# A change to a kernel

A Trainium2 kernel in Tile for eight cores. Each change is traced through the code before it is run; then its result is given, and at the end why.

## The inputs

From the reference program:

~~~python
kernel_name = 'mk_adj_resnorm_d2_adj_64_6da680'
def setup_float32(seed: int = 0):
    np.random.seed(seed)
    _w = jnp.asarray
    def _rec_inputs():
        import jax
        import jax.numpy as jnp
        _gk = jax.random.key(0)
        x = -9.806e-05 + 1 * jax.random.normal(jax.random.fold_in(_gk, 1), (4096, 64), jnp.float32)
        _a = jax.random.bernoulli(jax.random.fold_in(_gk, 2), 0.00390625, (4096, 4096))
        _af = _a.astype(jnp.float32)
        adj = _af
        return x, adj
    x, adj = _rec_inputs()
    def _L0_gnn_setup():
        import jax, jax.numpy as jnp
        import numpy as np
        N, D_IN, D_OUT = (8192, 64, 64)
        MAX_NEIGH = 100
        DECAY = 0.5
        key = jax.random.key(0)
        k1, k2, k3, k4 = jax.random.split(key, 4)
        stdv = 1.0 / np.sqrt(D_OUT)
        inputs = {'input': jax.random.normal(k1, (N, D_IN), dtype=jnp.float32), 'adj': jax.random.randint(k2, (N, N), 0, 2).astype(jnp.float32), 'weight': jax.random.uniform(k3, (D_IN, D_OUT), minval=-stdv, maxval=stdv, dtype=jnp.float32), 'bias': jax.random.uniform(k4, (D_OUT,), minval=-stdv, maxval=stdv, dtype=jnp.float32)}
        return inputs
    _L0_gnn_all = _L0_gnn_setup()
    _L0_gnn_in = {k: v for k, v in _L0_gnn_all.items() if k in ('weight', 'bias', )}
    del _L0_gnn_all
    def _L1_gnn_setup():
        import jax, jax.numpy as jnp
        import numpy as np
        N, D_IN, D_OUT = (16384, 64, 64)
        AVG_DEG = 32.0
        L2_EPS = 1e-12
        key = jax.random.key(0)
        kx, ka, kw, kb = jax.random.split(key, 4)
        X = jax.random.normal(kx, (N, D_IN), dtype=jnp.float32)
        adj = (jax.random.uniform(ka, (N, N)) < AVG_DEG / N).astype(jnp.float32)
        bound = 1.0 / np.sqrt(2 * D_IN)
        W = jax.random.uniform(kw, (2 * D_IN, D_OUT), dtype=jnp.float32, minval=-bound, maxval=bound)
        b = jax.random.uniform(kb, (D_OUT,), dtype=jnp.float32, minval=-bound, maxval=bound)
        return {'X': X, 'adj': adj, 'W': W, 'b': b}
    _L1_gnn_all = _L1_gnn_setup()
    _L1_gnn_in = {k: v for k, v in _L1_gnn_all.items() if k in ('W', 'b', )}
    del _L1_gnn_all
    return {
        "x": x,
        "adj": adj,
        "L0_gnn_weight": _L0_gnn_in["weight"],
        "L0_gnn_bias": _L0_gnn_in["bias"],
        "L1_gnn_W": _L1_gnn_in["W"],
        "L1_gnn_b": _L1_gnn_in["b"],
    }
def setup_inputs():
    return {k: jnp.asarray(v).astype(jnp.bfloat16) for k, v in setup_float32(0).items()}
~~~

## The kernel

This version passes the check below.

~~~python
from contextlib import ExitStack
import concourse.bass as bass
from concourse import mybir
def input_shard_spec():
    rows = ("core_a", "core_b", "hbm")
    return {"adj": (rows, None)}
ORDER = """
T0a T0b EV0a T1 EV0b M0 T2 EV1/A TOT0/P EV2/A M1 T3 CS0 TOT1/V EV3/A CB0 CS1 T4 CB1 M2 CT1 EV4/A M3 TOT2/P
T5 TOT3/V CT0 EV5/V RL1 T7 RL0 CS2 M4 EV7/A T6 CB2 TOT4/P M5 CT3 p0r EV6/A M7 T8 W1_1 TOT7/P W1_0 CT2 RL3 M6
T9 EV8/A TOT5/V p0/P TOT6/V p0pe F0_1 CS4 EV9/A M8 CS6 T10 CB4 W1_3 RL2 F0_0 CT5 CB6 EV10/A TOT8/V W0_0/P
T11 M9 p1a W0_1/V CT6 RL5 W1_2 TOT9/P p1ac T12 EV11/A F0_3 M10 CT7 F0_2 RL6 TOT10/P p1bm M11 T13 W1_5 p1b
RL7 CT4 TOT11/V W0_3/P W0_2/V CS8 EV12/A W1_7 CS10 F0_5 WX0 WX1 CB8 RL4 W1_6 W0_5/P T14 CB10 EV13/A M12 CT8
F0_6 TOT12/P CT9 W1_4 RL8 M13 T15 F0_4 RL9 TOT13/V CT10 W0_4/P p0c F0_7 CT11 W0_6/V EV14/A W1_8 CS12 W0_7/P
CS13 W1_9 WX4 CB12 EV15/A WX2 M14 WX3 F0_9 WX5 TOT14/P F0_8 WX6 RL10 WX7 CB13 DG0 M15 AG0 AG1 W1_10 RL11
W0_8/P HP0 HP1 TOT15/V CT12 F0_10 SQ0 CT13 SQ1 W1_11 W0_9/P RL12 LY0 CS14 LY1 CS15 DG4 RL13 CB14 W1_12 CT14
BC0 W0_10/P CB15 LX0 F0_12 XT0 CT15 F0_11 RL14 W1_13 WX8 W0_12/P W0_11/V DGC LX1 WX9 RL15 F0_13 WX10 W1_14
WX11 W0_13/P W1_15 L0_0 AG2 L0_1 F0_14 L0_2 L0_3 L0_4 F0_15 HP2 WX12 W0_14/V SQ2 WX13 W0_15/V XC0 WX14 LY2
WX15 LX2 BC1 L0_5 AG3 L0_6 L0_7 HP3 L1_0 XT1 SQ3 XT2 L1_1 L1_2 XC2 L1_3 LY3 L1_4 L1_5 L1_6 LX3 BC2 OW0 L1_7
XT3 OT0 L2_0 L2_1 XC3 L2_2 XC1 L2_3 L2_4 L2_5 OW1 L2_6 L2_7 OT1 DEG OP1 L3_0 OP0 L3_1 L3_2 OWN0 L3_3 L3_4
L3_5 OWN1 L3_6 L3_7
""".split()
def kernel(tc, ins, outs):
    nc = tc.nc
    BF, F32, I16 = mybir.dt.bfloat16, mybir.dt.float32, mybir.dt.int16
    AF, OP = mybir.ActivationFunctionType, mybir.AluOpType
    P, G, C, D = 128, 4, 16, 64
    W_SCALE = 2.0 ** 28
    MAX_NEIGH = 100
    x, adj, out = ins["x"], ins["adj"], outs[0]
    w0, b0, w1, b1 = ins["L0_gnn_weight"], ins["L0_gnn_bias"], ins["L1_gnn_W"], ins["L1_gnn_b"]
    NQ, E = 4, 66
    ET = mybir.EngineType
    with (
        tc.sbuf_pool(name="const", bufs=1) as cp,
        tc.sbuf_pool(name="big", bufs=1) as bp,
        tc.sbuf_pool(name="mt", bufs=16) as mp,
        tc.sbuf_pool(name="wt", bufs=16) as wp,
        tc.sbuf_pool(name="fb", bufs=8) as fp,
        tc.sbuf_pool(name="small", bufs=16) as sp,
        tc.psum_pool(name="ptr", bufs=2) as ptr,
        tc.psum_pool(name="pcnt", bufs=2) as pcnt,
        tc.psum_pool(name="pagg", bufs=2) as pagg,
        tc.psum_pool(name="pcs", bufs=2) as pcs,
        tc.manual_schedule(engines={ET.PE, ET.Activation, ET.DVE, ET.Pool, ET.SP}),
        ExitStack() as stack,
    ):
        adj_v = adj[:, :].rearrange("(h p b) j -> h b p j", h=2, p=P, b=2)
        steps = [(g, q) for g in range(G) for q in reversed(range(NQ))]
        NS = len(steps)
        a_nat = [bp.tile([P, 4, P, 2], BF, name=f"a_nat{n}") for n in range(NS)]
        def load_adj(n):
            g, q = steps[n]
            parts = 2 if n == 0 else 1
            w = 4 // parts
            for k in range(parts):
                nc.sync.dma_start(out=a_nat[n][:, k * w:(k + 1) * w].rearrange("p c q b -> p (c q b)"),
                                  in_=adj_v[g // 2, g % 2][:, q * 1024 + k * w * 256:q * 1024 + (k + 1) * w * 256])
        xs = bp.tile([P, C, 2, D], BF, name="xs")
        w0s = cp.tile([P, D], BF, name="w0s")
        w1tb = cp.tile([P, 3, D], BF, name="w1tb")
        nc.vector.memset(w1tb[D:P], 0.0)
        b0r = cp.tile([P, D], BF, name="b0r")
        b1bc = cp.tile([P, D], BF, name="b1bc")
        xv = x[:, :].rearrange("(c p b) d -> p c (b d)", p=P, b=2)
        def load_xs(q):
            nc.sync.dma_start(out=xs[:, q * 4:q * 4 + 4].rearrange("p c b d -> p c (b d)"), in_=xv[:, q * 4:q * 4 + 4, :])
        eps_ln = cp.tile([P, 1], F32, name="eps_ln")
        nc.vector.memset(eps_ln[:], 1e-5)
        act_warm = cp.tile([P, 1], F32, name="act_warm")
        nc.scalar.activation(out=act_warm[:], in_=eps_ln[:], func=AF.Abs_reciprocal_sqrt)
        for n in range(10):
            load_adj(n)
        pid = nc.sync.partition_id()
        xown = cp.tile([P, G, D], BF, name="xown")
        for h in range(2):
            nc.sync.dma_start(out=w0s[h * D:(h + 1) * D, :], in_=w0[:, :])
        nc.sync.dma_start(out=b0r[D:P, :], in_=b0[:].unsqueeze(0).broadcast_to([D, D]))
        nc.sync.dma_start(out=w1tb[0:D, 0:3:2, :], in_=w1[:, :].rearrange("(h k) d -> k h d", h=2))
        nc.sync.dma_start(
            out=xown[:].rearrange("p (h b) d -> p h (b d)", h=2),
            in_=x[bass.ds(pid * (G * P), G * P), :].rearrange("(h p b) d -> p h (b d)", p=P, b=2))
        for n in range(10, NS):
            if n < 14:
                load_xs(13 - n)
            load_adj(n)
        nc.sync.dma_start(out=b1bc[:], in_=b1[:].unsqueeze(0).broadcast_to([P, D]))
        halves = [slice(k * 32, k * 32 + 32) for k in range(4)]
        groups = [(0, 1), (2,), (3,)]
        every = [bp.tile([P, 8, len(gr), E], BF, name=f"every{k}") for k, gr in enumerate(groups)]
        fin = bp.tile([P, 8, G, D], BF, name="fin")
        ysend = [cp.tile([P, len(gr), E], BF, name=f"ysend{k}") for k, gr in enumerate(groups)]
        x1 = cp.tile([P, G, P], BF, name="x1")
        ob = cp.tile([P, G, D], BF, name="ob")
        warm = cp.tile([P, P], BF, name="warm")
        nc.vector.memset(warm[:], 0.0)
        ident = cp.tile([P, P], BF, name="ident")
        nc.gpsimd.memset(ident[:], 0.0)
        nc.gpsimd.affine_select(out=ident[:], in_=ident[:], compare_op=OP.not_equal, fill=1.0,
                                base=0, pattern=[[-1, P]], channel_multiplier=1)
        tri = cp.tile([P, P], BF, name="tri")
        nc.gpsimd.memset(tri[:], -256.0)
        nc.gpsimd.affine_select(out=tri[:], in_=tri[:], compare_op=OP.is_gt, fill=0.0,
                                base=0, pattern=[[-1, P]], channel_multiplier=1)
        cc = stack.enter_context(tc.collective(
            replica_groups=[list(range(8))], shared_outs=[e[:] for e in every] + [fin[ph] for ph in halves], sems=7))
        ustep = cp.tile([P, P], BF, name="ustep")
        nc.vector.memset(ustep[:, 0:64], 1.0)
        nc.vector.memset(ustep[:, 64:128], 0.0)
        bias_bits = cp.tile([P, 1], F32, name="bias_bits")
        nc.vector.memset(bias_bits[:], 128.0 * MAX_NEIGH)
        e64 = cp.tile([P, C], F32, name="e64")
        nc.vector.tensor_tensor(out=e64[:], in0=ident[:, 0:C], in1=ident[:, 64:64 + C], op=OP.add)
        sel = cp.tile([P, C, P], BF, name="sel")
        nc.vector.tensor_scalar(out=sel[:], in0=e64[:].unsqueeze(2).broadcast_to([P, C, P]),
                                scalar1=-256.0, scalar2=None, op0=OP.mult)
        nc.vector.tensor_copy(out=w1tb[0:D, 1, :], in_=ident[0:D, 0:D])
        cen = cp.tile([P, 2, D], BF, name="cen")
        nc.vector.tensor_scalar(out=cen[0:D, 0, :], in0=ident[0:D, 0:D], scalar1=1.0 / D, scalar2=None, op0=OP.subtract)
        xT = cp.tile([P, G, P], BF, name="xT")
        nc.vector.memset(xT[D:P], 0.0)
        for r in (64, 96):
            nc.vector.memset(xT[r:r + 1], 1.0)
        for k in range(3):
            nc.vector.memset(ysend[k][:, :, D:E], 1.0)
        nc.vector.memset(x1[:, :, D:P], 0.0)
        wps = pcs.tile([P, P], F32, name="wps", tag="cs")
        for _ in range(20):
            nc.tensor.matmul(out=wps[:], lhsT=warm[:], rhs=warm[:], start=True, stop=True)
        adjT = bp.tile([P, NQ, 8, G, P], BF, name="adjT")
        def of_tile(n):
            g, q = steps[n]
            return adjT[:, q, :, g % 2::2, (g // 2) * 64:(g // 2) * 64 + 64]
        w0c = cp.tile([P, 2, D], BF, name="w0c")
        b0h = cp.tile([P, D], BF, name="b0h")
        m0 = cp.tile([P, 1], F32, name="m0")
        mb = cp.tile([P, 1], F32, name="mb")
        bc = cp.tile([P, D], F32, name="bc")
        lo, hi = slice(D, P), slice(96, P)
        prep0 = [
            lambda e0: e0.tensor_reduce(out=m0[:], in_=w0s[:], axis=mybir.AxisListType.X, op=OP.add),
            lambda e0: e0.tensor_reduce(out=mb[lo], in_=b0r[lo], axis=mybir.AxisListType.X, op=OP.add),
            lambda e0: e0.tensor_scalar(out=m0[:], in0=m0[:], scalar1=1.0 / D, scalar2=None, op0=OP.mult),
            lambda e0: e0.tensor_scalar(out=mb[lo], in0=mb[lo], scalar1=1.0 / D, scalar2=None, op0=OP.mult),
            lambda e0: e0.tensor_scalar(out=w0c[:, 0, :], in0=w0s[:], scalar1=m0[:], scalar2=W_SCALE,
                                            op0=OP.subtract, op1=OP.mult),
            lambda e0: e0.tensor_scalar(out=bc[lo], in0=b0r[lo], scalar1=mb[lo], scalar2=None, op0=OP.subtract),
            lambda e0: e0.tensor_copy(out=b0h[lo], in_=bc[lo]),
            lambda e0: e0.tensor_copy(out=cen[D:96, 0, :], in_=bc[D:96]),
            lambda e0: e0.tensor_tensor(out=cen[hi, 0, :], in0=bc[hi], in1=b0h[hi], op=OP.subtract),
        ]
        def prep0_pe():
            pend["xtp"] = pt = pagg.tile([D, G, P], BF, name="xtp", tag="agg")
            for g in range(G):
                nc.tensor.transpose(out=pt[:, g, :], in_=xown[:, g, :], identity=ident[:])
        def prep0_copy():
            nc.scalar.copy(out=xT[0:D], in_=pend["xtp"][:])
        w0t = cp.tile([D, 2, P], BF, name="w0t")
        def prep1a():
            pend["w0tp"] = pt = pagg.tile([D, 2, P], BF, name="w0tp", tag="agg")
            nc.tensor.transpose(out=pt[:, 0, :], in_=w0c[:, 0, :], identity=ident[:])
            nc.tensor.transpose(out=pt[:, 1, :], in_=cen[:, 0, :], identity=ident[:])
        def prep1a_copy():
            nc.vector.tensor_copy(out=w0t[:], in_=pend["w0tp"][:])
        def prep1b():
            pend["pw"] = pw = pagg.tile([P, 2, D], F32, name="pw", tag="agg")
            for i in range(2):
                nc.tensor.matmul(out=pw[:, i, :], lhsT=w0t[:, i, :], rhs=w1tb[0:D, 2, :], start=True, stop=True,
                                 skip_group_check=True)
        def prep1b_copy():
            pw = pend["pw"]
            nc.scalar.copy(out=w0c[:, 1, :], in_=pw[:, 0, :])
            nc.scalar.copy(out=cen[:, 1, :], in_=pw[:, 1, :])
        grp = lambda g: (0, g) if g < 2 else (g - 1, 0)
        y_of = lambda g: ysend[grp(g)[0]][:, grp(g)[1], 0:D]
        by_name = {"V": nc.vector, "P": nc.gpsimd}
        pend = {}
        mT, tot, csb, ct, fb, wt, agg, ptl, csl = {}, {}, {}, {}, {}, {}, {}, {}, {}
        def s_T(n):
            ptl[n] = pt = ptr.tile([P, 2, 4, P], BF, name="pt")
            for i in range(4):
                for b in range(2):
                    nc.tensor.transpose(out=pt[:, b, i, :], in_=a_nat[n][:, i, :, b], identity=ident[:])
        def s_T0(b):
            ptl[0, b] = pt = (pagg if b else ptr).tile([P, 4, P], BF, name=f"pt0{b}", tag="agg" if b else "pt")
            for i in range(4):
                nc.tensor.transpose(out=pt[:, i, :], in_=a_nat[0][:, i, :, b], identity=ident[:])
        def s_EV0(b):
            nc.scalar.copy(out=of_tile(0)[:, b * 4:b * 4 + 4], in_=ptl[0, b][:].rearrange("j c (i s) -> j c s i", s=2))
        def s_EV(n, eng):
            (nc.scalar.copy if eng == "A" else nc.vector.tensor_copy)(
                out=of_tile(n), in_=ptl[n][:].rearrange("j b c (i s) -> j (b c) s i", s=2))
        def s_M(n):
            mT[n] = mp.tile([P, 2, 4, P], BF, name="mT")
            nc.vector.tensor_scalar(out=mT[n][:].rearrange("j b c (s i) -> j (b c) s i", s=2), in0=of_tile(n),
                                    scalar1=0.0, scalar2=0.5, op0=OP.not_equal, op1=OP.mult)
        def s_TOT(n, eng):
            tot[n] = mp.tile([P, 4, P], BF, name="tot")
            by_name[eng].tensor_tensor(out=tot[n][:], in0=mT[n][:, 0], in1=mT[n][:, 1], op=OP.add)
        def s_CS(ns):
            cs = pcs.tile([P, P], F32, name="cs", tag="cs")
            csl[ns[0]] = cs
            blocks = [(n, i) for n in ns for i in range(4)]
            for k, (n, i) in enumerate(blocks):
                h, c = i % 2, steps[n][1] * 4 + i
                nc.tensor.matmul(out=cs[h * D:(h + 1) * D, :], lhsT=ustep[:, 64 - c:128 - c],
                                 rhs=tot[n][:, i, :], start=(k < 2), stop=(k >= len(blocks) - 2),
                                 tile_position=(0, h * D), skip_group_check=True)
        def s_CSB(ns):
            new = sp.tile([P, P], BF, name="csb")
            if ns[0] % NQ == 0:
                nc.vector.tensor_copy(out=new[:], in_=csl[ns[0]][:])
            else:
                nc.vector.tensor_tensor(out=new[:], in0=csl[ns[0]][:], in1=csb[ns[0] - 1][:], op=OP.add)
            for n in ns:
                csb[n] = new
        def s_CT(n):
            g, q = steps[n]
            ct[n] = pcnt.tile([P, 4, P], F32, name="ct")
            nc.tensor.matmul(out=ct[n][:], lhsT=tri[:], rhs=tot[n][:], start=True, stop=False, skip_group_check=True)
            for i in range(3 if q == NQ - 1 else 4):
                nc.tensor.matmul(out=ct[n][:, i, :], lhsT=sel[:, q * 4 + i, :], rhs=csb[n][:],
                                 start=False, stop=True, skip_group_check=True)
        def s_RL(n):
            fb[n] = fp.tile([P, 4, P], I16, name="fb")
            nc.scalar.activation(out=fb[n][:], in_=ct[n][:], func=AF.Relu, bias=bias_bits[:], scale=1.0)
        f0 = {}
        def s_W1(n):
            wt[n] = wp.tile([P, 2, 4, P], BF, name="wt")
            nc.vector.tensor_tensor(out=wt[n][:, 1], in0=mT[n][:, 1], in1=fb[n][:].bitcast(BF), op=OP.mult)
        def s_F0(n):
            f0[n] = fp.tile([P, 4, P], BF, name="f0")
            nc.vector.tensor_tensor(out=f0[n][:], in0=fb[n][:].bitcast(BF), in1=wt[n][:, 1], op=OP.subtract)
        def s_W0(n, eng):
            by_name[eng].tensor_tensor(out=wt[n][:, 0], in0=mT[n][:, 0], in1=f0[n][:], op=OP.mult)
        def s_WX(n):
            g, q = steps[n]
            if n % NQ == 0:
                agg[g] = pagg.tile([P, 2 * P], F32, name="agg", tag="agg")
            for i in range(4):
                for b in range(2):
                    nc.tensor.matmul(out=agg[g][b * D:(b + 1) * D, 0:P], lhsT=xs[:, q * 4 + i, b, :], rhs=wt[n][:, b, i, :],
                                     start=(n % NQ == 0 and i == 0), stop=(n % NQ == NQ - 1 and i == 3),
                                     tile_position=(0, b * D), skip_group_check=True)
        aggb, rs = {}, {}
        def s_AG(g):
            aggb[g] = sp.tile([P, P], BF, name="aggb")
            nc.scalar.copy(out=aggb[g][:].rearrange("k (i s) -> k s i", s=2),
                           in_=agg[g][:, 0:P].rearrange("k (s i) -> k s i", s=2))
        def s_HP(g):
            hp = agg[g][:, P:2 * P]
            nc.tensor.matmul(out=hp, lhsT=xT[:, g, :], rhs=cen[:], start=True, stop=False, skip_group_check=True)
            nc.tensor.matmul(out=hp, lhsT=aggb[g][:], rhs=w0c[:], start=False, stop=True, skip_group_check=True)
        def s_SQ(g):
            sq = sp.tile([P, D], F32, name="sq")
            rs[g] = sp.tile([P, 1], F32, name="rs")
            nc.scalar.activation(out=sq[:], in_=agg[g][:, P:P + D], func=AF.Square, scale=0.125, accum_out=rs[g][:])
            nc.scalar.activation(out=rs[g][:], in_=rs[g][:], func=AF.Abs_reciprocal_sqrt, bias=eps_ln[:])
        def s_LY(g):
            nc.vector.tensor_scalar(out=y_of(g), in0=agg[g][:, P + D:P + 2 * D], scalar1=rs[g][:], scalar2=None, op0=OP.mult)
        def s_LX(g):
            nc.scalar.activation(out=x1[:, g, 0:D], in_=agg[g][:, P:P + D], func=AF.Copy, scale=rs[g][:])
        def perm_out(ap, b):
            return ap.rearrange("k (s b) (h i) -> k b h s i", b=2, h=2)[:, b]
        deg = cp.tile([P, G], F32, name="deg")
        deps = cp.tile([P, G], F32, name="deps")
        x1T = cp.tile([P, G, P], BF, name="x1T")
        ownt = cp.tile([P, G, D], F32, name="ownt")
        own = cp.tile([P, G, D], BF, name="own")
        x1p = cp.tile([P, G, D], F32, name="x1p")
        zpl = {}
        def s_L1(gg, r0=0, r1=8):
            k, j = grp(gg)
            n = D + 1 if gg < 3 else D
            if gg == 3 and "b0" not in zpl:
                zpl["b0"] = ptr.tile([P, 2, D], F32, name="zb0", tag="pt")
                zpl["b1"] = pcs.tile([P, 2, D], F32, name="zb1", tag="cs")
            if gg < 3 and "a" not in zpl:
                zpl["a"] = ptr.tile([P, G, E], F32, name="za", tag="pt")
            for r in range(r0, r1):
                for t in range(G):
                    nc.tensor.matmul(out=zpl["a"][:, t, 0:n] if gg < 3 else zpl[f"b{t % 2}"][:, t // 2, :],
                                     lhsT=rows_of(t, gg % 2, 2 * r + gg // 2), rhs=every[k][:, r, j, 0:n], start=(gg in (0, 3) and r == 0), stop=False,
                                     skip_group_check=True)
        def s_DGX(gg, r0, r1):
            if r0 == 0:
                zpl[1] = ptr.tile([P, G, 32], F32, name="dgx", tag="pt")
            for r in range(r0, r1):
                for t in range(G):
                    nc.tensor.matmul(out=zpl[1][:, t, :], lhsT=rows_of(t, gg % 2, 2 * r + gg // 2),
                                     rhs=ustep[:, 0:32], start=(r == 0), stop=(r == 7), skip_group_check=True)
        def rows_of(t, b, c):
            return adjT[:, c // 4, b * 4 + c % 4, t, :]
        dg3 = cp.tile([P, G], F32, name="dg3")
        def s_DEG():
            nc.vector.scalar_tensor_tensor(out=deg[:], in0=zpl["a"][:, :, D], scalar=1.0, in1=dg3[:], op0=OP.add, op1=OP.add)
            nc.vector.tensor_scalar(out=deg[:], in0=deg[:], scalar1=1.0, scalar2=None, op0=OP.max)
        def s_DEPS():
            nc.vector.tensor_scalar(out=deps[:], in0=deg[:], scalar1=1e-12, scalar2=None, op0=OP.mult)
            nc.vector.tensor_tensor(out=deps[:], in0=deps[:], in1=deps[:], op=OP.mult)
        def s_X1T(g):
            pend["x1t", g] = pt = pcs.tile([P, P], BF, name="x1t", tag="cs")
            nc.tensor.transpose(out=pt[:], in_=x1[:, g, :], identity=ident[:])
        def s_X1C(g):
            pt = pend["x1t", g]
            nc.scalar.copy(out=perm_out(x1T[:], g % 2)[:, g // 2], in_=pt[:].rearrange("k (i s) -> k s i", s=2))
        def s_OW(b):
            pend["ow", b] = ow = pcnt.tile([P, 2, 2, D], F32, name="ow", tag="ct")
            for i in range(2):
                t = 2 * i + b
                nc.tensor.matmul(out=ow[:, i], lhsT=x1T[:, t, :], rhs=w1tb[:, 0:2], start=True, stop=True,
                                 skip_group_check=True)
                nc.tensor.matmul(out=zpl["a"][:, t, 0:D], lhsT=x1T[:, t, :], rhs=w1tb[:, 2], start=False, stop=False,
                                 skip_group_check=True)
        def s_OT(b):
            ow = pend["ow", b]
            nc.vector.tensor_tensor(out=ownt[:, b::2, :], in0=ow[:, :, 0, :],
                                    in1=b1bc[:].unsqueeze(1).broadcast_to([P, 2, D]), op=OP.add)
        def s_OP(b):
            ow = pend["ow", b]
            nc.scalar.copy(out=x1p[:, b::2, :], in_=ow[:, :, 1, :])
        zab = cp.tile([P, 2, D], BF, name="zab")
        def s_OWN(b):
            if b == 1:
                for t in (1, 3):
                    nc.scalar.activation(out=own[:, t, :], in_=ownt[:, t, :], func=AF.Copy, scale=deg[:, t:t + 1])
                return
            for i in range(2):
                t = 2 * i + b
                nc.vector.scalar_tensor_tensor(out=own[:, t, :], in0=ownt[:, t, :], scalar=deg[:, t:t + 1],
                                               in1=zpl["a"][:, t, 0:D], op0=OP.mult, op1=OP.add)
        inc = {}
        def s_BC(k):
            inc[k] = cc.remote_dma_broadcast_einops(
                every[k][:].rearrange("p r g e -> p r (g e)"), ysend[k][:].rearrange("p g e -> p (g e)"),
                remote_sem=cc.sems[k], repeat="R p f -> S p R f")
        def s_wait(k):
            cc.wait_inc(cc.sems[k], inc[k], acquire=[every[k][:]])
        def s_L1x(gg, r):
            if r == 0 and gg != 1:
                s_wait(grp(gg)[0])
            s_L1(gg, r, r + 1)
        pairs = {ns[0]: ns for ns in ((0,), (1,), (2, 3), (4, 5), (6, 7), (8, 9), (10, 11), (12,), (13,), (14,), (15,))}
        ops = {
            "T": s_T, "EV": s_EV, "M": s_M, "TOT": s_TOT, "CS": lambda n: s_CS(pairs[n]),
            "CB": lambda n: s_CSB(pairs[n]), "CT": s_CT, "RL": s_RL, "W1_": s_W1, "F0_": s_F0, "W0_": s_W0, "WX": s_WX,
            "AG": s_AG, "HP": s_HP, "SQ": s_SQ, "LY": s_LY, "LX": s_LX, "XT": s_X1T, "XC": s_X1C, "BC": s_BC,
            "DG": lambda r: s_DGX(3, r, r + 4), "OW": s_OW, "OT": s_OT, "OP": s_OP, "OWN": s_OWN,
            "L0_": lambda r: s_L1x(0, r), "L1_": lambda r: s_L1x(1, r), "L2_": lambda r: s_L1x(2, r),
            "L3_": lambda r: s_L1x(3, r),
        }
        singles = {
            "p0pe": prep0_pe, "p0c": prep0_copy, "p1a": prep1a, "p1ac": prep1a_copy, "p1bm": prep1b, "p1b": prep1b_copy,
            "DGC": lambda: nc.scalar.copy(out=dg3[:], in_=zpl[1][:, :, 0]), "DEG": s_DEG, "T0a": lambda: s_T0(0), "T0b": lambda: s_T0(1),
            "EV0a": lambda: s_EV0(0), "EV0b": lambda: s_EV0(1),
            "p0r": lambda: [op(nc.vector) for op in prep0[:2]],
        }
        for token in ORDER:
            name, _, eng = token.partition("/")
            if name == "p0":
                for op in prep0[2:]:
                    op(by_name[eng])
            elif name in singles:
                singles[name]()
            else:
                stem = next(s for s in sorted(ops, key=len, reverse=True) if name.startswith(s))
                ops[stem](int(name[len(stem):]), *([eng] if eng else []))
        nc.vector.tensor_copy(out=zab[:], in_=zpl["a"][:, 1::2, 0:D])
        s_DEPS()
        nc.tensor.matmul(out=zpl["b0"][:], lhsT=ident[:], rhs=own[:, 0::2], start=False, stop=True, skip_group_check=True)
        nc.tensor.matmul(out=zpl["b1"][:], lhsT=ident[:], rhs=own[:, 1::2], start=False, stop=False, skip_group_check=True)
        nc.tensor.matmul(out=zpl["b1"][:], lhsT=ident[:], rhs=zab[:], start=False, stop=True, skip_group_check=True)
        z = cp.tile([P, G, D], F32, name="z")
        sqz = cp.tile([P, G, D], F32, name="sqz")
        ss = cp.tile([P, G], F32, name="ss")
        for i in range(2):
            nc.scalar.activation(out=z[:, i::2, :], in_=zpl[f"b{i}"][:], func=AF.Relu)
        for t in (0, 2, 1):
            nc.vector.scalar_tensor_tensor(out=sqz[:, t, :], in0=z[:, t, :], scalar=1.0, in1=z[:, t, :],
                                           op0=OP.mult, op1=OP.mult, accum_out=ss[:, t:t + 1])
        nc.scalar.activation(out=sqz[:, 3, :], in_=z[:, 3, :], func=AF.Square, accum_out=ss[:, 3:4])
        inv = cp.tile([P, G], F32, name="inv")
        nc.vector.tensor_tensor(out=ss[:], in0=ss[:], in1=deps[:], op=OP.max)
        nc.scalar.activation(out=inv[:], in_=ss[:], func=AF.Abs_reciprocal_sqrt)
        y = cp.tile([P, G, D], F32, name="y")
        sy = cp.tile([P, G], F32, name="sy")
        sq2 = cp.tile([P, G], F32, name="sq2")
        ysq = cp.tile([P, G, D], F32, name="ysq")
        nm = cp.tile([P, G], F32, name="nm")
        m2 = cp.tile([P, G], F32, name="m2")
        rs1 = cp.tile([P, G], F32, name="rs1")
        for t in range(G):
            nc.vector.scalar_tensor_tensor(out=y[:, t, :], in0=z[:, t, :], scalar=inv[:, t:t + 1],
                                           in1=x1p[:, t, :], op0=OP.mult, op1=OP.add, accum_out=sy[:, t:t + 1])
            if t < 3:
                nc.scalar.activation(out=ysq[:, t, :], in_=y[:, t, :], func=AF.Square, accum_out=sq2[:, t:t + 1])
        nc.vector.scalar_tensor_tensor(out=m2[:], in0=sy[:], scalar=-1.0 / D, in1=sy[:], op0=OP.mult, op1=OP.mult)
        nc.vector.scalar_tensor_tensor(out=ysq[:, 3, :], in0=y[:, 3, :], scalar=1.0, in1=y[:, 3, :],
                                       op0=OP.mult, op1=OP.mult, accum_out=sq2[:, 3:4])
        nc.vector.tensor_scalar(out=nm[:], in0=sy[:], scalar1=1.0 / D, scalar2=None, op0=OP.mult)
        nc.vector.tensor_tensor(out=m2[:], in0=m2[:], in1=sq2[:], op=OP.add)
        nc.scalar.activation(out=rs1[:], in_=m2[:], func=AF.Abs_reciprocal_sqrt, bias=eps_ln[:], scale=1.0 / D)
        for t in (2, 3):
            nc.vector.tensor_scalar(out=y[:, t, :], in0=y[:, t, :], scalar1=nm[:, t:t + 1], scalar2=None, op0=OP.subtract)
        for t in range(G):
            if t < 2:
                nc.vector.tensor_scalar(out=ob[:, t, :], in0=y[:, t, :], scalar1=nm[:, t:t + 1],
                                        scalar2=rs1[:, t:t + 1], op0=OP.subtract, op1=OP.mult)
            else:
                nc.scalar.activation(out=ob[:, t, :], in_=y[:, t, :], func=AF.Copy, scale=rs1[:, t:t + 1])
        incC = [cc.remote_dma_broadcast_einops(
            fin[ph].rearrange("p r g d -> p r (g d)"), ob[ph].rearrange("p g d -> p (g d)"),
            remote_sem=cc.sems[3 + i], repeat="R p f -> S p R f") for i, ph in enumerate(halves)]
        for i, ph in enumerate(halves):
            cc.wait_inc(cc.sems[3 + i], incC[i], acquire=[fin[ph]])
            nc.sync.dma_start(out=out[:, :].rearrange("(r p t) d -> p r (t d)", r=8, p=P, t=G)[ph],
                              in_=fin[ph].rearrange("p r t d -> p r (t d)"))
~~~

## The check

Each version is built for the chip and then run in the instruction-level simulator with its race detector on. The run must end, and the outputs must be finite and agree with the reference within bounds. A version can fail by a data race, a semaphore race, a deadlock, NaN or inf, wrong values, a read of memory that it has not written, or a refusal by the build. The simulator fills memory that was never written with NaN and refuses most reads of bytes that still belong to an earlier tile. Tile gives a tile its slot at its first write; tiles of one tag take their slots in the order in which the code first writes them, while other ready work may be reordered; a deadlock over slots is found when the kernel is built.

## Change 1, to the kernel above

~~~diff
--- before.py
+++ after.py
@@ -13,9 +13,9 @@
 F0_6 TOT12/P CT9 W1_4 RL8 M13 T15 F0_4 RL9 TOT13/V CT10 W0_4/P p0c F0_7 CT11 W0_6/V EV14/A W1_8 CS12 W0_7/P
 CS13 W1_9 WX4 CB12 EV15/A WX2 M14 WX3 F0_9 WX5 TOT14/P F0_8 WX6 RL10 WX7 CB13 DG0 M15 AG0 AG1 W1_10 RL11
 W0_8/P HP0 HP1 TOT15/V CT12 F0_10 SQ0 CT13 SQ1 W1_11 W0_9/P RL12 LY0 CS14 LY1 CS15 DG4 RL13 CB14 W1_12 CT14
-BC0 W0_10/P CB15 LX0 F0_12 XT0 CT15 F0_11 RL14 W1_13 WX8 W0_12/P W0_11/V DGC LX1 WX9 RL15 F0_13 WX10 W1_14
-WX11 W0_13/P W1_15 L0_0 AG2 L0_1 F0_14 L0_2 L0_3 L0_4 F0_15 HP2 WX12 W0_14/V SQ2 WX13 W0_15/V XC0 WX14 LY2
-WX15 LX2 BC1 L0_5 AG3 L0_6 L0_7 HP3 L1_0 XT1 SQ3 XT2 L1_1 L1_2 XC2 L1_3 LY3 L1_4 L1_5 L1_6 LX3 BC2 OW0 L1_7
+BC0 W0_10/P CB15 LX0 F0_12 CT15 F0_11 RL14 W1_13 WX8 W0_12/P W0_11/V DGC LX1 WX9 RL15 F0_13 WX10 W1_14 WX11
+W0_13/P W1_15 L0_0 AG2 L0_1 F0_14 L0_2 L0_3 L0_4 F0_15 HP2 WX12 W0_14/V SQ2 WX13 W0_15/V WX14 LY2 WX15 LX2
+BC1 L0_5 AG3 L0_6 L0_7 HP3 L1_0 XT0 XT1 SQ3 XC0 XT2 L1_1 L1_2 XC2 L1_3 LY3 L1_4 L1_5 L1_6 LX3 BC2 OW0 L1_7
 XT3 OT0 L2_0 L2_1 XC3 L2_2 XC1 L2_3 L2_4 L2_5 OW1 L2_6 L2_7 OT1 DEG OP1 L3_0 OP0 L3_1 L3_2 OWN0 L3_3 L3_4
 L3_5 OWN1 L3_6 L3_7
 """.split()
~~~

### Trace

1. The diff only edits the `ORDER` string, and in four lines of it.
 - `XT0` leaves its place between `F0_12` and `CT15` and goes to just after `L1_0`, before `XT1`. It touches `x1[:, 0, :]`, `ident`, and a `pcs` tile of tag `cs` (one PSUM bank, `[128,128]` bf16).
 - `XC0` leaves its place between `W0_15/V` and `WX14` and goes between `SQ3` and `XT2`. It reads that PSUM tile and writes part of `x1T`.
 - All other tokens are re-wrapped.

2. Is a token lost or doubled in the re-wrap? `WX11` moves up to the end of the first line. `WX15 LX2` moves up to the end of the second. The third begins `BC1 L0_5 AG3`. `XT0` and `XC0` each occur once, and the rest keep their order. `s_X1C(0)` looks up `pend["x1t", 0]`, which `s_X1T(0)` sets five tokens before `XC0` in the new string, so the Python lookup succeeds.

3. Does the slot sequence of tag `cs` change? The first-write sequence before was CS14, CS15, XT0, XT1, XT2, XT3, zb1. It is the same now, since XT0 still follows CS15 and still precedes XT1. There are two slots, A and B. CS14 is released by `CB14` and CS15 by `CB15`, both in the string before `LX0`. XT0 takes one (call it A) and XT1 takes B. XT2 then needs a free slot, and A is released by `XC0`, which is issued before `XT2` in the string. B is still held, because `XC1` comes only after `L2_2`.

4. Does XT3 then find a slot? `XC2` follows `L1_2` and frees A; `XT3` comes after `L1_7`. XT3 takes A while XT1 keeps B. zb1 is first written at `L3_0`, after both `XC3` and `XC1`. Every tile therefore has a slot released by an earlier token.

5. Could the engines' queues form a cycle?
 - PE now runs `HP3`, `L1_0`, `XT0`, `XT1`, `XT2`, `L1_1`.
 - ACT runs `AG3`, `SQ3`, `XC0`, `XC2`, `LX3`.
 - `SQ3` needs `HP3`, which is earlier on PE than XT0. `XC0` needs `XT0`. `XT2` needs `XC0` for the slot and `LX2` for its data. `XC2` needs `XT2`.
 Each edge points from an earlier token to a later one, so no cycle arises inside a core.

6. Could a cycle cross cores? XT0 now stands behind `L0_0`, where `s_wait(0)` waits for all cores' first broadcast. That broadcast, `BC0`, depends on `LY0` and `LY1`, which need `SQ0`, `SQ1`, `HP0`, `HP1`. None of these needs XT0 or XC0. `L1_0` adds no wait (`gg != 1` fails). `BC1` needs `LY2` and `BC2` needs `LY3`. `LY3` needs `SQ3`, issued on ACT ahead of XC0. The semaphores and increments are untouched.

7. Does XT0 read finished data? It reads `x1[:, 0, :]`: columns 0 to 63 from `LX0`, still earlier, and 64 to 127 from `nc.vector.memset(x1[:, :, D:P], 0.0)`. `LX1` and `LX2` now precede XT0 but write `x1[:, 1, 0:64]` and `x1[:, 2, 0:64]`, disjoint bytes. `LX3` writes index 3. Nothing overwrites index 0.

8. Is `x1T` complete before its reader? `perm_out(x1T[:], g % 2)[:, g // 2]` for g=0 writes t=0 and t=2, columns 0 to 63; g=2 writes the same t, columns 64 to 127. `OW0` (b=0) reads t=0 and t=2. Both XC0 and XC2 precede `OW0`, which still stands after `BC2`. For the last trip, `OW1` reads t=1 and t=3, filled by XC1 and XC3, unchanged. Had XC0 landed after `OW0`, memory never written would have been read; it does not.

9. Can PSUM banks collide? The four pools hold two banks each, eight in all, matching the eight banks the Trainium skill gives. XT1 writes B while XC0 reads A, so PE and ACT are on different banks. XT2's write to A is held by the release that follows XC0's read. The transposes are whole unit-stride 128-element bf16 rows, unchanged from before.

10. Do neighbours that lost XT0 or XC0 rely on them? `CT15` uses `pcnt` and `tot[15]`; `WX14` uses `agg[3]`, `xs` and `wt[14]`. Neither touches `x1`, `x1T` or a `cs` tile, so neither needs data or a slot from the moved tokens.

11. Weighing: no fault was found. The riskiest point is XT2's slot, needed while XT0 and XT1 fill both; `SQ3 XC0 XT2` closes it, since XC0 stands before XT2. The change delays a transpose without breaking an order, and the forecast is that it passes.

Verdict before the run: it passes the check (chance of passing: 95 in 100).

### Result

The version passed the check.

## Why change 1 passed

A near version deadlocked:

~~~text
concourse.bass_interp.DeadlockException: Deadlock detected!
Tile x1t_1059 (needed by I-1060, InstMatmult from kernel.py::302) is waiting for a slot of tag 'cs' of pool 'pcs' (bufs=2); all of that tag's slots are held by x1t_1051, x1t_1053.
If the tiles on a line above must be live at the same time, raise bufs= for their tag or give some of them another tag.
Core 0, ins I-1061, InstMatmult from kernel.py::281 deadlocked waiting for instruction I-1060, InstMatmult from kernel.py::302 to start in instruction I-1061
Core 0, ins I-1062, InstMatmult from kernel.py::281 deadlocked waiting for instruction I-1061, InstMatmult from kernel.py::281 to start in instruction I-1062
[cut]
~~~

From that version to this one:

~~~diff
--- before.py
+++ after.py
@@ -16,6 +16,6 @@
 BC0 W0_10/P CB15 LX0 F0_12 CT15 F0_11 RL14 W1_13 WX8 W0_12/P W0_11/V DGC LX1 WX9 RL15 F0_13 WX10 W1_14 WX11
 W0_13/P W1_15 L0_0 AG2 L0_1 F0_14 L0_2 L0_3 L0_4 F0_15 HP2 WX12 W0_14/V SQ2 WX13 W0_15/V WX14 LY2 WX15 LX2
-BC1 L0_5 AG3 L0_6 L0_7 HP3 L1_0 XT0 XT1 SQ3 XT2 L1_1 L1_2 XC2 L1_3 LY3 L1_4 L1_5 L1_6 LX3 BC2 OW0 L1_7 XT3
-OT0 L2_0 L2_1 XC3 L2_2 XC0 XC1 L2_3 L2_4 L2_5 OW1 L2_6 L2_7 OT1 DEG OP1 L3_0 OP0 L3_1 L3_2 OWN0 L3_3 L3_4
+BC1 L0_5 AG3 L0_6 L0_7 HP3 L1_0 XT0 XT1 SQ3 XC0 XT2 L1_1 L1_2 XC2 L1_3 LY3 L1_4 L1_5 L1_6 LX3 BC2 OW0 L1_7
+XT3 OT0 L2_0 L2_1 XC3 L2_2 XC1 L2_3 L2_4 L2_5 OW1 L2_6 L2_7 OT1 DEG OP1 L3_0 OP0 L3_1 L3_2 OWN0 L3_3 L3_4
 L3_5 OWN1 L3_6 L3_7
 """.split()
~~~

The riskiest point is tag `cs`: `pcs` has `bufs=2`, and `XT0 XT1` fill both slots before `XT2` needs one. `SQ3 XC0 XT2` keeps it right. ACT runs in token order under `tc.manual_schedule`, so `XC0` reads XT0's tile and frees its slot without waiting on `XT2`.

The near version has `XT0 XT1 SQ3 XT2 L1_1 L1_2 XC2`, with `XC0 XC1` only after `L2_2`. XT2's slot waits for `XC0`. `XC0` stands behind `XC2` on ACT, and `XC2` reads the tile that `XT2` must write, which closes the cycle. The message names tag `cs` with both slots held by `x1t_1051` and `x1t_1053`, by their adjacent numbers the tiles of `XT0 XT1`, and `x1t_1059`, needed by I-1060, waiting for one, so I-1060 is XT2's transpose. I-1061 and I-1062 queue behind it, likely the `s_L1` matmuls.

The deciding rule, two slots each freed only after its tile's last access, here its reader, comes from the code and the message. The near version also puts `OW0` ahead of `XC0`, so `x1T[:, 0, :]` and `x1T[:, 2, :]` would lack columns 0 to 63 (not run). Here `XC0` precedes `OW0`.

On a chip. No chip run of this version is shown, and a pass in the simulator leaves that open.

The trace in hindsight. The forecast was right. Steps 3 to 5 decided it, by following `XC0`'s release into `XT2`.
Step 1, "in four lines of it", is false: three lines are replaced, and the `XT3` line is context.
Step 2, "sets five tokens before `XC0`", is false: in `XT0 XT1 SQ3 XC0` it is three. The lookup still succeeds.
Step 6, "`s_wait(0)` waits", is false: `cc.wait_inc` only declares the count, and the matmuls reading `every[0]` wait. The order on PE is the same.
The pass settles the slots, when the kernel is built, and, in the simulator, the cross-core order. Step 8's remark on `XC0` after `OW0` describes what the near version's string does, though the deadlock came first.

To carry over. When a token that frees a PSUM slot moves in a fixed engine order, list the live tiles of its tag and check that at least one freeing read comes, on its own engine, before any instruction that depends on the tile waiting for that slot.
